# A change to a kernel

A Trainium2 kernel in Tile. Each change is traced through the code before it is run; then its result is given, and at the end why.

## The inputs

The reference program's inputs, by name, type and shape:

~~~text
x: float32 [4, 64, 256, 256]
L0_conv_z: float32 [1, 256, 33]
L0_conv_Xw1: float32 [33, 64]
L0_conv_Xb1: float32 [64]
L0_conv_Xw2: float32 [64, 64]
L0_conv_Xb2: float32 [64]
L0_conv_Xw3: float32 [64, 64]
L0_conv_Xb3: float32 [64]
L0_conv_Xwo: float32 [64, 64]
L0_conv_Xfreq: float32 [1, 64]
L0_conv_Yw1: float32 [33, 64]
L0_conv_Yb1: float32 [64]
L0_conv_Yw2: float32 [64, 64]
L0_conv_Yb2: float32 [64]
L0_conv_Yw3: float32 [64, 64]
L0_conv_Yb3: float32 [64]
L0_conv_Ywo: float32 [64, 64]
L0_conv_Yfreq: float32 [1, 64]
L0_conv_bias: float32 [64]
~~~

## The kernel

This version passes the check below.

~~~python
import math
from contextlib import ExitStack
import concourse.bass as bass
import concourse.tile as tile
from concourse import mybir
from concourse.masks import make_identity
from concourse._compat import with_exitstack
F32 = mybir.dt.float32
AF = mybir.ActivationFunctionType
ALU = mybir.AluOpType
AX = mybir.AxisListType
NB, C, L = 4, 64, 256
P, H2 = 128, 2
EMB, ORDER = 33, 64
PIX = L * L
CG = 8
STEP = 9
NJ = 29
NSAMP = (NB * PIX + STEP - 1) // STEP
EPS = 0.01
N_ITER = 5
GW = P + L
FP = 4096
TP1 = 6.28125
TP2 = 0.001934051513671875
TP3 = 2.0 * math.pi - TP1 - TP2
MAGIC = 12582912.0
@with_exitstack
def conv_whiten_kernel(ctx: ExitStack, tc: tile.TileContext, a: dict, out: bass.AP):
    nc = tc.nc
    x = a["x"]
    const = ctx.enter_context(tc.tile_pool(name="const", bufs=1))
    big = ctx.enter_context(tc.tile_pool(name="big", bufs=3))
    tpool = ctx.enter_context(tc.tile_pool(name="tpool", bufs=2))
    o1pool = ctx.enter_context(tc.tile_pool(name="o1pool", bufs=3))
    ns = ctx.enter_context(tc.tile_pool(name="ns", bufs=2))
    dram = ctx.enter_context(tc.tile_pool(name="dram", bufs=1, space=bass.MemoryType.DRAM))
    psA = ctx.enter_context(tc.tile_pool(name="psA", bufs=3, space=bass.MemoryType.PSUM))
    psB = ctx.enter_context(tc.tile_pool(name="psB", bufs=3, space=bass.MemoryType.PSUM))
    psC = ctx.enter_context(tc.tile_pool(name="psC", bufs=1, space=bass.MemoryType.PSUM))
    y_d = [dram.tile([C, PIX], F32, tag=f"y{n}", name=f"y_d{n}") for n in range(NB)]
    g_d = dram.tile([P, GW], F32, tag="g", name="g_d")
    scratch = big.tile([P, 16, L], F32, tag="out", name="scratch")
    zT = scratch[0:EMB, 0, :]
    nc.sync.dma_start(out=zT, in_=a["zT"])
    w1 = const.tile([EMB, 2 * ORDER], F32, tag="w1", name="w1")
    wbd = [const.tile([P, P], F32, tag=f"wbd{i}", name=f"wbd{i}") for i in range(3)]
    bcol = [const.tile([P, 1], F32, tag=f"bcol{i}", name=f"bcol{i}") for i in range(3)]
    freq = const.tile([P, 1], F32, tag="freq", name="freq")
    for w in wbd:
        nc.gpsimd.memset(w, 0.0)
    for i, f in enumerate("XY"):
        half = slice(i * ORDER, (i + 1) * ORDER)
        nc.sync.dma_start(out=w1[:, half], in_=a[f + "w1"])
        for w, name in zip(wbd, ("w2", "w3", "wo")):
            nc.scalar.dma_start(out=w[half, half], in_=a[f + name])
        for b, name in zip(bcol, ("b1", "b2", "b3")):
            nc.sync.dma_start(out=b[half, :], in_=a[f + name].rearrange("(p o) -> p o", o=1))
        nc.sync.dma_start(out=freq[half, :], in_=a[f + "freq"].rearrange("o p -> p o"))
    decay = scratch[:, 1, :]
    nc.scalar.dma_start(out=decay, in_=a["decay"])
    mask = const.tile([P, NB, H2, STEP], F32, tag="mask", name="mask")
    nc.scalar.dma_start(out=mask, in_=a["mask"])
    bias = const.tile([P, C], F32, tag="bias", name="bias")
    nc.scalar.dma_start(out=bias, in_=a["bias"].partition_broadcast(P))
    def load_x(g, n):
        t = big.tile([P, CG, H2, L], F32, tag="in", name=f"x_{g}_{n}")
        nc.sync.dma_start(
            out=t.rearrange("p c b w -> p (c b) w"),
            in_=x[n, g * CG : (g + 1) * CG].rearrange("c (b p) w -> p (c b) w", p=P),
        )
        return t
    steps = [(g, n) for g in range(C // CG) for n in range(NB)]
    loaded = {s: load_x(*s) for s in steps[:2]}
    ident = const.tile([P, P], F32, tag="ident", name="ident")
    make_identity(nc, ident)
    ones = const.tile([P, P], F32, tag="ones", name="ones")
    nc.gpsimd.memset(ones, 1.0)
    samp = const.tile([P, NB, H2, NJ, C + 1], F32, tag="samp", name="samp")
    nc.gpsimd.memset(samp[:, :, :, :, C : C + 1], 1.0)
    h, wt = zT, w1
    for i in range(3):
        pm = psA.tile([P, H2, L], F32, tag="psA", name=f"pm{i}")
        nc.tensor.matmul(pm[:, 0, :], lhsT=wt, rhs=h, start=True, stop=True)
        arg, k, nxt = (scratch[:, 2 + 3 * i + u, :] for u in range(3))
        nc.vector.tensor_scalar(arg, pm[:, 0, :], bcol[i], freq, ALU.add, ALU.mult)
        nc.vector.tensor_scalar(k, arg, 1.0 / (2.0 * math.pi), MAGIC, ALU.mult, ALU.add)
        nc.vector.tensor_scalar(k, k, MAGIC, None, ALU.subtract)
        for part in (TP1, TP2, TP3):
            nc.vector.scalar_tensor_tensor(arg, k, -part, arg, ALU.mult, ALU.add)
        nc.vector.tensor_scalar(arg, arg, 3.1415925, -3.1415925, ALU.min, ALU.max)
        nc.scalar.activation(nxt, arg, AF.Sin)
        h = nxt
        wt = wbd[i]
    pf = psA.tile([P, H2, L], F32, tag="psA", name="pf")
    nc.tensor.matmul(pf[:, 0, :], lhsT=wt, rhs=h, start=True, stop=True)
    taps = scratch[:, 11:13, :].rearrange("p a w -> p (a w)")[:, 0:GW]
    nc.gpsimd.memset(taps[:, L:GW], 0.0)
    nc.vector.tensor_tensor(taps[:, 0:L], pf[:, 0, :], decay, ALU.mult)
    nc.scalar.dma_start(out=g_d, in_=taps)
    def load_toeplitz(g):
        t = tpool.tile([P, 2, CG, L], F32, tag="toep", name=f"toep_{g}")
        for f in range(2):
            nc.sync.dma_start(
                out=t[:, f],
                in_=bass.AP(
                    tensor=g_d.tensor,
                    offset=g_d.offset + (f * C + g * CG) * GW,
                    ap=[[1, P], [GW, CG], [1, L]],
                ),
            )
        return t
    def toeplitz_product(ps, src, t):
        for m in range(H2):
            cols = slice(m * P, (m + 1) * P)
            nc.tensor.matmul(ps[:, m, :], lhsT=src[:, 0, cols], rhs=t[:, ::-1], start=True, stop=False)
            nc.tensor.matmul(
                ps[:, m, P:L], lhsT=src[:, 1, cols], rhs=t[:, : P - 1 : -1], start=False, stop=True
            )
    def pack_ops(g, n, yt):
        def op(b, s):
            nj = (L - s + STEP - 1) // STEP
            src = yt[:, :, b, s : s + STEP * (nj - 1) + 1 : STEP]
            dst = samp[:, n, b, 0:nj, g * CG : (g + 1) * CG].rearrange("p j c -> p c j")
            m = mask[:, n, b, s : s + 1]
            if s == 0:
                nc.vector.tensor_scalar(dst, src, m, None, ALU.mult)
            else:
                nc.vector.scalar_tensor_tensor(dst, src, m, dst, ALU.mult, ALU.add)
        return [(lambda b=b, s=s: op(b, s)) for b in range(H2) for s in range(STEP)]
    todo = []
    toep = {0: load_toeplitz(0)}
    pending = None
    def second(item):
        g, n, c, xt, yt, o1 = item
        p2 = psB.tile([P, H2, L], F32, tag="psB", name=f"p2_{g}_{n}_{c}")
        toeplitz_product(p2, o1, toep[g][:, 1, c, :])
        ch = g * CG + c
        nc.vector.scalar_tensor_tensor(
            yt[:, c], xt[:, c], bias[:, ch : ch + 1], p2, ALU.mult, ALU.add
        )
        for _ in range(3):
            if todo:
                todo.pop(0)()
        if c == CG - 1:
            nc.gpsimd.dma_start(
                out=y_d[n][g * CG : (g + 1) * CG, :].rearrange(
                    "c (b p w) -> p (c b) w", p=P, w=L
                ),
                in_=yt.rearrange("p c b w -> p (c b) w"),
            )
            todo.extend(pack_ops(g, n, yt))
    for i, (g, n) in enumerate(steps):
        if i + 2 < len(steps):
            loaded[steps[i + 2]] = load_x(*steps[i + 2])
        if n == 1 and g + 1 < C // CG:
            toep[g + 1] = load_toeplitz(g + 1)
        xt = loaded.pop((g, n))
        yt = big.tile([P, CG, H2, L], F32, tag="out", name=f"y_{g}_{n}")
        for c in range(CG):
            p1 = psA.tile([P, H2, L], F32, tag="psA", name=f"p1_{g}_{n}_{c}")
            toeplitz_product(p1, xt[:, c], toep[g][:, 0, c, :])
            o1 = o1pool.tile([P, H2, L], F32, tag="o1", name=f"o1_{g}_{n}_{c}")
            nc.scalar.copy(o1, p1)
            if pending is not None:
                second(pending)
            pending = (g, n, c, xt, yt, o1)
    second(pending)
    for f in todo:
        f()
    pieces = [(n, q) for n in range(NB) for q in range(PIX // 2 // FP)]
    def load_y(n, q):
        t = big.tile([P, FP], F32, tag="in", name=f"yi_{n}_{q}")
        for b in range(2):
            at = b * (PIX // 2) + q * FP
            nc.sync.dma_start(out=t[b * C : (b + 1) * C, :], in_=y_d[n][:, at : at + FP])
        return t
    loaded = {s: load_y(*s) for s in pieces[:2]}
    pc = psC.tile([C, C + 1], F32, tag="psC", name="pc")
    every = [(n, b, j) for n in range(NB) for b in range(H2) for j in range(NJ)]
    for i, (n, b, j) in enumerate(every):
        nc.tensor.matmul(
            pc,
            lhsT=samp[:, n, b, j, 0:C],
            rhs=samp[:, n, b, j, :],
            start=(i == 0),
            stop=(i == len(every) - 1),
        )
    cov = const.tile([C, C + 1], F32, tag="cov", name="cov")
    nc.vector.tensor_scalar(cov, pc, 1.0 / NSAMP, None, ALU.mult)
    twice = const.tile([C, 2, C], F32, tag="twice", name="twice")
    for b in range(2):
        nc.vector.tensor_copy(twice[:, b, :], ident[0:C, 0:C])
    pd = psC.tile([P, C + 1], F32, tag="psD", name="pd")
    nc.tensor.matmul(pd, lhsT=twice.rearrange("p b c -> p (b c)"), rhs=cov, start=True, stop=True)
    A = const.tile([P, P], F32, tag="A", name="A")
    nc.vector.tensor_scalar(A, ident, EPS, None, ALU.mult)
    mean = const.tile([P, 1], F32, tag="mean", name="mean")
    nc.vector.tensor_copy(mean, pd[:, C : C + 1])
    for b in range(2):
        half = slice(b * C, (b + 1) * C)
        nc.vector.tensor_tensor(A[half, half], pd[half, 0:C], A[half, half], ALU.add)
    def root(v, name):
        s0 = ns.tile([P, 1], F32, tag="s0", name=name + "_0")
        nc.scalar.activation(s0, v, AF.Sqrt)
        r = ns.tile([P, 1], F32, tag="rr", name=name + "_r")
        nc.vector.reciprocal(r, s0)
        s1 = ns.tile([P, 1], F32, tag="s1", name=name + "_1")
        nc.vector.scalar_tensor_tensor(s1, v, r, s0, ALU.mult, ALU.add)
        s2 = const.tile([P, 1], F32, tag=name, name=name)
        nc.vector.tensor_scalar(s2, s1, 0.5, None, ALU.mult)
        return s2
    sq = ns.tile([P, P], F32, tag="sq", name="sq")
    nc.vector.tensor_tensor(sq, A, A, ALU.mult)
    rowsum = ns.tile([P, 1], F32, tag="rowsum", name="rowsum")
    nc.vector.tensor_reduce(rowsum, sq, AX.X, ALU.add)
    pn = psC.tile([P, C + 1], F32, tag="psD", name="pn")
    nc.tensor.matmul(pn[:, 0:1], lhsT=ones, rhs=rowsum, start=True, stop=True)
    ssq = ns.tile([P, 1], F32, tag="ssq", name="ssq")
    nc.vector.tensor_scalar(ssq, pn[:, 0:1], 0.5, None, ALU.mult)
    norm = root(ssq, "norm")
    rnorm = ns.tile([P, 1], F32, tag="rnorm", name="rnorm")
    nc.vector.reciprocal(rnorm, norm)
    snorm = root(norm, "snorm")
    rsnorm = ns.tile([P, 1], F32, tag="rsnorm", name="rsnorm")
    nc.vector.reciprocal(rsnorm, snorm)
    i15 = const.tile([P, P], F32, tag="i15", name="i15")
    nc.vector.tensor_scalar(i15, ident, 1.5, None, ALU.mult)
    def product(lhsT, rhs, name):
        p = psA.tile([P, rhs.shape[1]], F32, tag="psA", name=name)
        nc.tensor.matmul(p, lhsT=lhsT, rhs=rhs, start=True, stop=True)
        return p
    def keep(p, name, tag):
        t = ns.tile([P, P], F32, tag=tag, name=name)
        nc.vector.tensor_copy(t, p)
        return t
    Y = ns.tile([P, P], F32, tag="Y", name="Y0")
    nc.vector.tensor_scalar(Y, A, rnorm, None, ALU.mult)
    Z = None
    for it in range(N_ITER):
        ZY = Y if Z is None else product(Z, Y, f"ZY{it}")
        T = ns.tile([P, P], F32, tag="T", name=f"T{it}")
        nc.vector.scalar_tensor_tensor(T, ZY, -0.5, i15, ALU.mult, ALU.add)
        newZ = T if Z is None else keep(product(T, Z, f"TZ{it}"), f"Z{it}", "Z")
        if it < N_ITER - 1:
            Y = keep(product(Y, T, f"YT{it}"), f"Y{it + 1}", "Y")
        Z = newZ
    W = const.tile([P, P], F32, tag="W", name="W")
    nc.vector.tensor_scalar(W, Z, rsnorm, None, ALU.mult)
    shift = const.tile([P, 1], F32, tag="shift", name="shift")
    nc.vector.tensor_scalar(shift, product(W, mean, "pw"), -1.0, None, ALU.mult)
    for i, (n, q) in enumerate(pieces):
        if i + 2 < len(pieces):
            loaded[pieces[i + 2]] = load_y(*pieces[i + 2])
        yt = loaded.pop((n, q))
        ot = big.tile([P, FP], F32, tag="out", name=f"o_{n}_{q}")
        for u in range(FP // 512):
            cols = slice(u * 512, (u + 1) * 512)
            pool, tag = ((psA, "psA"), (psB, "psB"))[u % 2]
            po = pool.tile([P, 512], F32, tag=tag, name=f"po_{n}_{q}_{u}")
            nc.tensor.matmul(po, lhsT=W, rhs=yt[:, cols], start=True, stop=True)
            if u % 2 == 0:
                nc.scalar.activation(ot[:, cols], po, AF.Identity, bias=shift)
            else:
                nc.vector.tensor_scalar(ot[:, cols], po, shift, None, ALU.add)
        o = out[n].rearrange("c h w -> c (h w)")
        for b in range(2):
            at = b * (PIX // 2) + q * FP
            nc.gpsimd.dma_start(out=o[:, at : at + FP], in_=ot[b * C : (b + 1) * C, :])
def _constants():
    import numpy as np
    t = np.linspace(0.0, 1.0, L).astype(np.float32)
    lo, hi = math.log(0.01) / 1.5, math.log(0.01) / 0.3
    deltas = np.linspace(lo, hi, C).astype(np.float32)
    d = np.exp(-(t[None, :] * np.abs(deltas)[:, None]).astype(np.float64))
    decay = np.concatenate([d / (2 * L), d])[:, ::-1].astype(np.float32)
    p, n, b, s = np.ogrid[0:P, 0:NB, 0:H2, 0:STEP]
    mask = ((n * PIX + (b * P + p) * L + s) % STEP == 0).astype(np.float32)
    return {"decay": decay, "mask": mask}
_MLP = [f + k for f in "XY" for k in ("w1", "b1", "w2", "b2", "w3", "b3", "wo", "freq")]
def kernel(**inputs):
    import numpy as np
    import concourse.bacc as bacc
    from concourse.bass_utils import run_bass_kernel_spmd
    given = {"x": inputs["x"], "zT": np.asarray(inputs["L0_conv_z"])[0, ::-1].T}
    for k in _MLP + ["bias"]:
        given[k] = inputs["L0_conv_" + k]
    given.update(_constants())
    nc = bacc.Bacc("TRN2", target_bir_lowering=False, num_devices=1)
    arrays, aps = {}, {}
    for k, v in given.items():
        v = np.ascontiguousarray(v)
        arrays[f"in_{k}_dram"] = v
        aps[k] = nc.dram_tensor(
            f"in_{k}_dram", v.shape, mybir.dt.from_np(v.dtype), kind="ExternalInput"
        ).ap()
    out = nc.dram_tensor("out_0_dram", (NB, C, L, L), F32, kind="ExternalOutput").ap()
    with tile.TileContext(nc) as tc:
        conv_whiten_kernel(tc, aps, out)
    r = run_bass_kernel_spmd(nc, [arrays], core_ids=[0])
    return r.results[0]["out_0_dram"]
~~~

## The check

Each version is built for the chip and then run in the instruction-level simulator with its race detector on. The run must end, and the outputs must be finite and agree with the reference within bounds. A version can fail by a data race, a semaphore race, a deadlock, NaN or inf, wrong values, a read of memory that it has not written, or a refusal by the build. The simulator fills memory that was never written with NaN and refuses most reads of bytes that still belong to an earlier tile. Tile gives a tile its slot at its first write; tiles of one tag take their slots in the order in which the code first writes them, while other ready work may be reordered; a deadlock over slots is found when the kernel is built.

## Change 1, to the kernel above

~~~diff
--- before.py
+++ after.py
@@ -6,14 +6,17 @@
 from concourse.masks import make_identity
 from concourse._compat import with_exitstack
 F32 = mybir.dt.float32
+I32 = mybir.dt.int32
 AF = mybir.ActivationFunctionType
 ALU = mybir.AluOpType
 AX = mybir.AxisListType
+FENCE = mybir.DependencyInfo(mybir.DependencyClass.Sync, mybir.DependencyReason.ANTI)
 NB, C, L = 4, 64, 256
 P, H2 = 128, 2
 EMB, ORDER = 33, 64
 PIX = L * L
 CG = 8
+HP = P // 2
 STEP = 9
 NJ = 29
 NSAMP = (NB * PIX + STEP - 1) // STEP
@@ -32,19 +35,24 @@
     const = ctx.enter_context(tc.tile_pool(name="const", bufs=1))
     big = ctx.enter_context(tc.tile_pool(name="big", bufs=3))
     tpool = ctx.enter_context(tc.tile_pool(name="tpool", bufs=2))
-    o1pool = ctx.enter_context(tc.tile_pool(name="o1pool", bufs=3))
+    o1pool = ctx.enter_context(tc.tile_pool(name="o1pool", bufs=6))
     ns = ctx.enter_context(tc.tile_pool(name="ns", bufs=2))
     dram = ctx.enter_context(tc.tile_pool(name="dram", bufs=1, space=bass.MemoryType.DRAM))
-    psA = ctx.enter_context(tc.tile_pool(name="psA", bufs=3, space=bass.MemoryType.PSUM))
-    psB = ctx.enter_context(tc.tile_pool(name="psB", bufs=3, space=bass.MemoryType.PSUM))
+    psA = ctx.enter_context(tc.tile_pool(name="psA", bufs=1, space=bass.MemoryType.PSUM))
     psC = ctx.enter_context(tc.tile_pool(name="psC", bufs=1, space=bass.MemoryType.PSUM))
+    banks = [0]
+    def bank():
+        banks[0] += 1
+        return banks[0] % 7
+    def psum(j, shape, name):
+        return psA.tile(shape, F32, tag=f"psA{j}", name=name)
     y_d = [dram.tile([C, PIX], F32, tag=f"y{n}", name=f"y_d{n}") for n in range(NB)]
     g_d = dram.tile([P, GW], F32, tag="g", name="g_d")
     scratch = big.tile([P, 16, L], F32, tag="out", name="scratch")
     zT = scratch[0:EMB, 0, :]
     nc.sync.dma_start(out=zT, in_=a["zT"])
-    w1 = const.tile([EMB, 2 * ORDER], F32, tag="w1", name="w1")
-    wbd = [const.tile([P, P], F32, tag=f"wbd{i}", name=f"wbd{i}") for i in range(3)]
+    w1 = scratch[0:EMB, 13, 0:P]
+    wbd = [scratch[:, 13, P:L], scratch[:, 14, 0:P], scratch[:, 14, P:L]]
     bcol = [const.tile([P, 1], F32, tag=f"bcol{i}", name=f"bcol{i}") for i in range(3)]
     freq = const.tile([P, 1], F32, tag="freq", name="freq")
     for w in wbd:
@@ -59,16 +67,21 @@
         nc.sync.dma_start(out=freq[half, :], in_=a[f + "freq"].rearrange("o p -> p o"))
     decay = scratch[:, 1, :]
     nc.scalar.dma_start(out=decay, in_=a["decay"])
-    mask = const.tile([P, NB, H2, STEP], F32, tag="mask", name="mask")
-    nc.scalar.dma_start(out=mask, in_=a["mask"])
+    mask_in = const.tile([P, NB, H2, STEP], I32, tag="mask", name="mask_in")
+    nc.scalar.dma_start(out=mask_in, in_=a["mask"])
+    mask = psC.tile([P, NB, H2, STEP], I32, tag="mask", name="mask")
+    nc.vector.tensor_copy(mask, mask_in)
     bias = const.tile([P, C], F32, tag="bias", name="bias")
     nc.scalar.dma_start(out=bias, in_=a["bias"].partition_broadcast(P))
+    def halves(images, tile_):
+        rows = images.rearrange("c (b p w) -> p (c b) w", p=P, w=L)
+        parts = tile_.rearrange("p c b w -> p (c b) w")
+        return [(rows[HP:], parts[:HP]), (rows[:HP], parts[HP:])]
     def load_x(g, n):
         t = big.tile([P, CG, H2, L], F32, tag="in", name=f"x_{g}_{n}")
-        nc.sync.dma_start(
-            out=t.rearrange("p c b w -> p (c b) w"),
-            in_=x[n, g * CG : (g + 1) * CG].rearrange("c (b p) w -> p (c b) w", p=P),
-        )
+        images = x[n, g * CG : (g + 1) * CG].rearrange("c h w -> c (h w)")
+        for d, s in halves(images, t):
+            nc.sync.dma_start(out=s, in_=d)
         return t
     steps = [(g, n) for g in range(C // CG) for n in range(NB)]
     loaded = {s: load_x(*s) for s in steps[:2]}
@@ -78,9 +91,10 @@
     nc.gpsimd.memset(ones, 1.0)
     samp = const.tile([P, NB, H2, NJ, C + 1], F32, tag="samp", name="samp")
     nc.gpsimd.memset(samp[:, :, :, :, C : C + 1], 1.0)
+    nc.gpsimd.memset(samp[:, :, :, NJ - 1, 0:C], 0.0)
     h, wt = zT, w1
     for i in range(3):
-        pm = psA.tile([P, H2, L], F32, tag="psA", name=f"pm{i}")
+        pm = psum(bank(), [P, H2, L], f"pm{i}")
         nc.tensor.matmul(pm[:, 0, :], lhsT=wt, rhs=h, start=True, stop=True)
         arg, k, nxt = (scratch[:, 2 + 3 * i + u, :] for u in range(3))
         nc.vector.tensor_scalar(arg, pm[:, 0, :], bcol[i], freq, ALU.add, ALU.mult)
@@ -92,7 +106,7 @@
         nc.scalar.activation(nxt, arg, AF.Sin)
         h = nxt
         wt = wbd[i]
-    pf = psA.tile([P, H2, L], F32, tag="psA", name="pf")
+    pf = psum(bank(), [P, H2, L], "pf")
     nc.tensor.matmul(pf[:, 0, :], lhsT=wt, rhs=h, start=True, stop=True)
     taps = scratch[:, 11:13, :].rearrange("p a w -> p (a w)")[:, 0:GW]
     nc.gpsimd.memset(taps[:, L:GW], 0.0)
@@ -101,71 +115,104 @@
     def load_toeplitz(g):
         t = tpool.tile([P, 2, CG, L], F32, tag="toep", name=f"toep_{g}")
         for f in range(2):
-            nc.sync.dma_start(
-                out=t[:, f],
-                in_=bass.AP(
-                    tensor=g_d.tensor,
-                    offset=g_d.offset + (f * C + g * CG) * GW,
-                    ap=[[1, P], [GW, CG], [1, L]],
-                ),
-            )
+            for half in range(2):
+                nc.sync.dma_start(
+                    out=t[half * HP : (half + 1) * HP, f],
+                    in_=bass.AP(
+                        tensor=g_d.tensor,
+                        offset=g_d.offset + (f * C + g * CG) * GW,
+                        ap=[[1, HP], [GW, CG], [1, L]],
+                    ),
+                )
         return t
-    def toeplitz_product(ps, src, t):
-        for m in range(H2):
-            cols = slice(m * P, (m + 1) * P)
-            nc.tensor.matmul(ps[:, m, :], lhsT=src[:, 0, cols], rhs=t[:, ::-1], start=True, stop=False)
-            nc.tensor.matmul(
-                ps[:, m, P:L], lhsT=src[:, 1, cols], rhs=t[:, : P - 1 : -1], start=False, stop=True
-            )
+    def toeplitz_products(units):
+        sums = {}
+        last = {}
+        for k in range(L // HP):
+            for u, unit in enumerate(units):
+                for r in range(2):
+                    if unit[r] is not None and k == 0:
+                        sums[u, r] = psum(unit[r][0], [P, H2, L], unit[r][1])
+                for m in range(H2):
+                    for low in range(2):
+                        r = (k + low + 1) % 2
+                        if unit[r] is None:
+                            continue
+                        _, _, src, t = unit[r]
+                        parts = slice(low * HP, (low + 1) * HP)
+                        stop = HP * k - 1 if k else None
+                        mm = nc.tensor.matmul(
+                            sums[u, r][:, m, HP * k : L],
+                            lhsT=src[parts, k // 2, m * P : (m + 1) * P],
+                            rhs=t[parts, : stop : -1] if k else t[parts, ::-1],
+                            start=(k == 0 and m == 0),
+                            stop=(k == L // HP - 1 and m == H2 - 1),
+                            skip_group_check=True,
+                        )
+                        if m == 0 and k > 0:
+                            tc.add_manual_dep(mm.ins, last[u, r], FENCE, reason="row tile")
+                        last[u, r] = mm.ins.name
+        return sums
     def pack_ops(g, n, yt):
-        def op(b, s):
+        def op(s):
             nj = (L - s + STEP - 1) // STEP
-            src = yt[:, :, b, s : s + STEP * (nj - 1) + 1 : STEP]
-            dst = samp[:, n, b, 0:nj, g * CG : (g + 1) * CG].rearrange("p j c -> p c j")
-            m = mask[:, n, b, s : s + 1]
-            if s == 0:
-                nc.vector.tensor_scalar(dst, src, m, None, ALU.mult)
-            else:
-                nc.vector.scalar_tensor_tensor(dst, src, m, dst, ALU.mult, ALU.add)
-        return [(lambda b=b, s=s: op(b, s)) for b in range(H2) for s in range(STEP)]
+            src = yt[:, :, :, s : s + STEP * (nj - 1) + 1 : STEP].rearrange("p c b j -> p b j c")
+            dst = samp[:, n, :, 0:nj, g * CG : (g + 1) * CG]
+            m = mask[:, n, :, s : s + 1].unsqueeze(3).to_broadcast([P, H2, nj, CG])
+            nc.vector.copy_predicated(dst, m, src)
+        return [(lambda s=s: op(s)) for s in range(STEP)]
     todo = []
     toep = {0: load_toeplitz(0)}
-    pending = None
-    def second(item):
-        g, n, c, xt, yt, o1 = item
-        p2 = psB.tile([P, H2, L], F32, tag="psB", name=f"p2_{g}_{n}_{c}")
-        toeplitz_product(p2, o1, toep[g][:, 1, c, :])
-        ch = g * CG + c
-        nc.vector.scalar_tensor_tensor(
-            yt[:, c], xt[:, c], bias[:, ch : ch + 1], p2, ALU.mult, ALU.add
-        )
-        for _ in range(3):
-            if todo:
-                todo.pop(0)()
-        if c == CG - 1:
-            nc.gpsimd.dma_start(
-                out=y_d[n][g * CG : (g + 1) * CG, :].rearrange(
-                    "c (b p w) -> p (c b) w", p=P, w=L
-                ),
-                in_=yt.rearrange("p c b w -> p (c b) w"),
-            )
-            todo.extend(pack_ops(g, n, yt))
-    for i, (g, n) in enumerate(steps):
-        if i + 2 < len(steps):
-            loaded[steps[i + 2]] = load_x(*steps[i + 2])
-        if n == 1 and g + 1 < C // CG:
-            toep[g + 1] = load_toeplitz(g + 1)
-        xt = loaded.pop((g, n))
-        yt = big.tile([P, CG, H2, L], F32, tag="out", name=f"y_{g}_{n}")
-        for c in range(CG):
-            p1 = psA.tile([P, H2, L], F32, tag="psA", name=f"p1_{g}_{n}_{c}")
-            toeplitz_product(p1, xt[:, c], toep[g][:, 0, c, :])
-            o1 = o1pool.tile([P, H2, L], F32, tag="o1", name=f"o1_{g}_{n}_{c}")
-            nc.scalar.copy(o1, p1)
-            if pending is not None:
-                second(pending)
-            pending = (g, n, c, xt, yt, o1)
-    second(pending)
+    pending = []
+    def group(first, second):
+        units = [[None, None] for _ in range(2)]
+        for u in range(2):
+            if second is not None:
+                g, n, c, _, _, o1s = second
+                units[u][1] = (bank(), f"p2_{g}_{n}_{c + u}", o1s[u], toep[g][:, 1, c + u, :])
+            if first is not None:
+                g, n, c, xt, _, _ = first
+                units[u][0] = (bank(), f"p1_{g}_{n}_{c + u}", xt[:, c + u], toep[g][:, 0, c + u, :])
+        sums = toeplitz_products(units)
+        for u in range(2):
+            if first is not None:
+                g, n, c, _, _, o1s = first
+                o1 = o1pool.tile([P, H2, L], F32, tag="o1", name=f"o1_{g}_{n}_{c + u}")
+                for half in range(2):
+                    nc.scalar.copy(
+                        o1.rearrange("p b (e w) -> p b e w", e=2)[:, :, half],
+                        sums[u, 0].rearrange("p b (e w) -> p b e w", e=2)[:, :, 1 - half],
+                    )
+                o1s.append(o1)
+            if second is not None:
+                g, n, c, xt, yt, _ = second
+                ch = g * CG + c + u
+                nc.vector.scalar_tensor_tensor(
+                    yt[:, c + u], xt[:, c + u], bias[:, ch : ch + 1], sums[u, 1],
+                    ALU.mult, ALU.add,
+                )
+        if second is not None:
+            for _ in range(3):
+                if todo:
+                    todo.pop(0)()
+            if c == CG - 2:
+                for d, s in halves(y_d[n][g * CG : (g + 1) * CG, :], yt):
+                    nc.gpsimd.dma_start(out=d, in_=s)
+                todo.extend(pack_ops(g, n, yt))
+    with tc.manual_schedule(engines={mybir.EngineType.PE}):
+        for i, (g, n) in enumerate(steps):
+            if i + 2 < len(steps):
+                loaded[steps[i + 2]] = load_x(*steps[i + 2])
+            if n == 1 and g + 1 < C // CG:
+                toep[g + 1] = load_toeplitz(g + 1)
+            xt = loaded.pop((g, n))
+            yt = big.tile([P, CG, H2, L], F32, tag="out", name=f"y_{g}_{n}")
+            for c in range(0, CG, 2):
+                item = (g, n, c, xt, yt, [])
+                group(item, pending.pop(0) if len(pending) == 2 else None)
+                pending.append(item)
+        for item in pending:
+            group(None, item)
     for f in todo:
         f()
     pieces = [(n, q) for n in range(NB) for q in range(PIX // 2 // FP)]
@@ -176,7 +223,7 @@
             nc.sync.dma_start(out=t[b * C : (b + 1) * C, :], in_=y_d[n][:, at : at + FP])
         return t
     loaded = {s: load_y(*s) for s in pieces[:2]}
-    pc = psC.tile([C, C + 1], F32, tag="psC", name="pc")
+    pc = psum(bank(), [C, C + 1], "pc")
     every = [(n, b, j) for n in range(NB) for b in range(H2) for j in range(NJ)]
     for i, (n, b, j) in enumerate(every):
         nc.tensor.matmul(
@@ -191,7 +238,7 @@
     twice = const.tile([C, 2, C], F32, tag="twice", name="twice")
     for b in range(2):
         nc.vector.tensor_copy(twice[:, b, :], ident[0:C, 0:C])
-    pd = psC.tile([P, C + 1], F32, tag="psD", name="pd")
+    pd = psum(bank(), [P, C + 1], "pd")
     nc.tensor.matmul(pd, lhsT=twice.rearrange("p b c -> p (b c)"), rhs=cov, start=True, stop=True)
     A = const.tile([P, P], F32, tag="A", name="A")
     nc.vector.tensor_scalar(A, ident, EPS, None, ALU.mult)
@@ -214,7 +261,7 @@
     nc.vector.tensor_tensor(sq, A, A, ALU.mult)
     rowsum = ns.tile([P, 1], F32, tag="rowsum", name="rowsum")
     nc.vector.tensor_reduce(rowsum, sq, AX.X, ALU.add)
-    pn = psC.tile([P, C + 1], F32, tag="psD", name="pn")
+    pn = psum(bank(), [P, C + 1], "pn")
     nc.tensor.matmul(pn[:, 0:1], lhsT=ones, rhs=rowsum, start=True, stop=True)
     ssq = ns.tile([P, 1], F32, tag="ssq", name="ssq")
     nc.vector.tensor_scalar(ssq, pn[:, 0:1], 0.5, None, ALU.mult)
@@ -227,7 +274,7 @@
     i15 = const.tile([P, P], F32, tag="i15", name="i15")
     nc.vector.tensor_scalar(i15, ident, 1.5, None, ALU.mult)
     def product(lhsT, rhs, name):
-        p = psA.tile([P, rhs.shape[1]], F32, tag="psA", name=name)
+        p = psum(bank(), [P, rhs.shape[1]], name)
         nc.tensor.matmul(p, lhsT=lhsT, rhs=rhs, start=True, stop=True)
         return p
     def keep(p, name, tag):
@@ -256,8 +303,7 @@
         ot = big.tile([P, FP], F32, tag="out", name=f"o_{n}_{q}")
         for u in range(FP // 512):
             cols = slice(u * 512, (u + 1) * 512)
-            pool, tag = ((psA, "psA"), (psB, "psB"))[u % 2]
-            po = pool.tile([P, 512], F32, tag=tag, name=f"po_{n}_{q}_{u}")
+            po = psum(bank(), [P, 512], f"po_{n}_{q}_{u}")
             nc.tensor.matmul(po, lhsT=W, rhs=yt[:, cols], start=True, stop=True)
             if u % 2 == 0:
                 nc.scalar.activation(ot[:, cols], po, AF.Identity, bias=shift)
@@ -275,7 +321,8 @@
     d = np.exp(-(t[None, :] * np.abs(deltas)[:, None]).astype(np.float64))
     decay = np.concatenate([d / (2 * L), d])[:, ::-1].astype(np.float32)
     p, n, b, s = np.ogrid[0:P, 0:NB, 0:H2, 0:STEP]
-    mask = ((n * PIX + (b * P + p) * L + s) % STEP == 0).astype(np.float32)
+    row = b * P + (p + HP) % P
+    mask = ((n * PIX + row * L + s) % STEP == 0).astype(np.int32)
     return {"decay": decay, "mask": mask}
 _MLP = [f + k for f in "XY" for k in ("w1", "b1", "w2", "b2", "w3", "b3", "wo", "freq")]
 def kernel(**inputs):
~~~

### Trace

1. The hunks in diff order.
 - New `I32`, `FENCE`, `HP = 64`.
 - `o1pool` goes from 3 to 6 buffers. `psA`/`psB` become seven one-buffer tags `psA0..6`, rotated by `bank()`.
 - `w1` and `wbd` move into `scratch` rows 13 and 14.
 - The mask becomes int32, copied to PSUM in `psC`.
 - `halves` and `load_x` swap the 64-row halves.
 - `samp` column `NJ-1` is zeroed.
 - `load_toeplitz` loads the same 64 rows into both partition halves.
 - `toeplitz_products` uses K=64 row tiles with a fence. `pack_ops` uses `copy_predicated`.
 - `group` replaces `second`, works two channels at a time, and copies `o1` in two swapped pieces. The PE is manually scheduled.
 - `pc`, `pd`, `pn`, `product` and `po` take `psum(bank(), ...)`. The constant mask gets `row = b * P + (p + HP) % P`.

2. SBUF space is near the limit, so it is added in bytes.
 - `big`: 2 tags × 3 × 16384 = 98304. `tpool`: 32768. `samp`: 4·2·29·65·4 = 60320. `o1`: 6 × 2048 = 12288. Sum 203680.
 - Remaining `const`: mask 288, bias 256, six 512-byte matrices 3072, cov about 288, eight small columns at 32 = 256; together 4160.
 - `ns`: 4 × 512 × 2 = 4096, plus 7 × 32 × 2 = 448.
 - Total 212384. The Trainium skill's SBUF page gives about 208 KiB usable. It fits by about 450 bytes.

3. PSUM: does the bank count fit? `[P, 2, 256]` F32 is 2048 bytes, one bank; seven tags and the mask (288 bytes, padded to a bank) make eight. Fits exactly.

4. Weights in `scratch`: `w1` is `[0:EMB, 13, 0:P]`, and `wbd` takes `13, P:L` and both halves of 14. The MLP uses rows 2 to 10 and the taps 11 to 12. Nothing overlaps, and memset and DMA write each before its matmul.

5. Mask operand: `nc.vector.copy_predicated(dst, m, src)` has one PSUM input (int32, VectorE-written, 4-byte) and SBUF data, all starting at partition 0. The limit of one PSUM tensor input holds. Are all `samp` slots written? Each row and b has exactly one s in 0..8 with mask 1. For s ≤ 3, nj = 29; for s ≥ 4, nj = 28, and slot 28 keeps the memset zero. Slots 0..27 are always covered. Closed.

6. Do two row tiles write one bank at once? `r = (k + low + 1) % 2`: at k=0, low=0 serves r=1 and low=1 serves r=0; at k=1 they exchange. Each (u, r) has its own bank among four consecutive values mod 7. Where a bank passes to the other row tile, m=0 and k>0, `tc.add_manual_dep(mm.ins, last[u, r], FENCE, ...)` names the sum's previous matmul (k-1, m=1) with a Sync dependency. The m=1 matmul uses the same row tile behind m=0, and matmuls start and complete in program order. The hazard that the Trainium skill's PSUM page describes for different row tiles is closed by that line.

7. Accumulation bits: only k=0, m=0 has `start`, clearing the whole bank's bits. m=1 at k=0 then finds clear bits and overwrites; k=1, 2, 3 add over columns 64k..255, already written. The last, k=3, m=1, stops. Correct under the zero-region rule.

8. Toeplitz values: `t[half*64+p, f, c, j] = g[p+j]`. For k=1, `t[parts, :63:-1]` gives j = 255..64 into columns 64..255, so output column 64+i gets tap i−p for row 64+p. For k=3, 64 columns. Right, provided that `src` supplies row block k in order.

9. Row order of `src`. For x, `rows[HP:]` goes to partitions 0..63, so partition p holds row b·128 + (p+64)%128. At k=0, r=0 takes low=1, partitions 64..127, rows 0..63: right. At k=1, low=0, rows 64..127: right. For `o1`, r=1 takes low=0 at k=0, partitions 0..63, natural w order; `o1`'s partition is the image column, unpermuted. Right.

10. Slots: a group with first item i reads `o1` of i−2 and writes `o1` of i; items i−2, i−1, i hold six tiles, equal to `bufs=6`. The last two items drain through `group(None, item)`. `load_x` for step i+2 needs the slot of step i−1, whose last readers run in the first two groups of step i and do not need that load. `toep[g+1]` at n=1 waits for `toep[g-1]`, last read in n=0. No cycle.

11. The second product's output rows. Its `lhsT` is `o1[parts, k//2, m*P:(m+1)*P]`, so output partition p of block m is whatever image row sits in `o1` column m·128+p. The add `yt[:, c+u] = xt*bias + sums[u, 1]` pairs that with x row m·128 + (p+64)%128. Does the copy deliver that permutation? `sums[u, 0].rearrange("p b (e w) -> p b e w", e=2)` splits L = 256 into e=2 and w=128. `[:, :, half]` receives `[:, :, 1 - half]`, so `o1` columns 0..127 get rows 128..255, and columns 128..255 get rows 0..127. What is needed is an exchange of 64-column halves inside each 128 block.

12. With numbers: m=0, p=0 needs row 64. `o1` column 0 holds p1 column 128, so row 128's convolution is added to row 64 of `xt*bias`. m=1, p=0 needs row 192 and gets row 0. Could a later line undo it? `sums` columns are natural by step 8; `halves` stores partition 0, b=0 to row 64; the mask also takes partition 0 as row 64. Nothing reverses it, so every row of every channel carries another row's convolution. All values stay finite, with no unwritten byte read.

13. Tail: `pc`, `pd`, `pn`, `product` and `po` each take one bank at first write, at most 2048 bytes. Seven rotating tags leave room, since each reader follows its writer. Closed.

14. Weighing: space, banks, fence, bits and slots close in the printed lines. The wrong column swap acts on every schedule and shifts the convolution term relative to the `x*bias` term and to the stored row. The forecast is a run that ends with finite outputs differing from the reference.

Verdict before the run: it gives wrong values (chance of passing: 4 in 100).

### Result

The version failed with a data race.

~~~text
PsumBankConflict: PSUM bank conflict (core 0): PE WRITE(p1_0_0_0_177) and the earlier PE WRITE(p1_0_0_0_177) both use PSUM bank 4, partitions 0-31, and nothing orders them: the earlier instruction is PE instruction #6 and engine PE is only synchronized with PE instructions through #4. PSUM collision: two Tensor Engine matmuls from different row tiles (stationary operands at SBUF partitions 64 and 0, tiling mode 64x128) write the same PSUM bank quadrant (partitions 0-127 and 0-127) without ordering. The PE array runs different row tiles of one tiling mode concurrently; on trn2 this is NRT error 1004 (PSUM_COLLISION) at 4 or more fp32 columns per matmul and silently wrong sums at 1-2 columns.
Prior Instruction I-179 :  PE Matmult out=[dt.float32@p1_0_0_0_177_set+256:[[512, 128], [1, 256]]] in=[dt.float32@toep_0_166_set+262399:[[4096, 64], [-1, 256]], dt.float32@x_0_0_115_set+262272:[[4096, 64], [1, 128]]] start_tensor_calc=False stop_tensor_calc=False tile_size=(64, 128) tile_position=(64, 0) 
Current Instruction I-183 :  PE Matmult wait:S[DMAHW1_49]>=64 out=[dt.float32@p1_0_0_0_177_set+64:[[512, 128], [1, 192]]] in=[dt.float32@toep_0_166_set+255:[[4096, 64], [-1, 192]], dt.float32@x_0_0_115_set:[[4096, 64], [1, 128]]] start_tensor_calc=False stop_tensor_calc=False tile_size=(64, 128) tile_position=(0, 0) 
~~~

## Trying a fix

The message names two writes of `p1_0_0_0`: I-179 (`k=0`, `m=1`, row tile 64, columns 256 on) and I-183 (`k=1`, `m=0`, row tile 0, column 64 on). PE #6 is I-179, after four MLP matmuls and `m=0`. I-183 waits only for a DMA; #4 is `pf`. So `add_manual_dep` on `last[u, r]` was reached but gave no PE wait. Likely the `ANTI` reason in `FENCE` lets queue order satisfy the same-engine edge, which does not order row tiles. This repair is to supply a completion wait; a `DATA` reason should ask for one and covers every fence. Separately, as steps 11 and 12 found, the `o1` copy swaps 128-column halves where each 128 block needs its 64-column halves exchanged; that is mended too.

~~~diff
--- before.py
+++ after.py
@@ -11,5 +11,5 @@
 ALU = mybir.AluOpType
 AX = mybir.AxisListType
-FENCE = mybir.DependencyInfo(mybir.DependencyClass.Sync, mybir.DependencyReason.ANTI)
+FENCE = mybir.DependencyInfo(mybir.DependencyClass.Sync, mybir.DependencyReason.DATA)
 NB, C, L = 4, 64, 256
 P, H2 = 128, 2
@@ -181,6 +181,6 @@
                 for half in range(2):
                     nc.scalar.copy(
-                        o1.rearrange("p b (e w) -> p b e w", e=2)[:, :, half],
-                        sums[u, 0].rearrange("p b (e w) -> p b e w", e=2)[:, :, 1 - half],
+                        o1.rearrange("p b (m e w) -> p b m e w", m=H2, e=2)[:, :, :, half],
+                        sums[u, 0].rearrange("p b (m e w) -> p b m e w", m=H2, e=2)[:, :, :, 1 - half],
                     )
                 o1s.append(o1)
~~~

A `DATA` edge should make each `m=0`, `k>0` matmul wait for the sum's previous matmul, and `m=1` follows on the same row tile. The new copy puts row 64 in `o1` column 0 and row 0 in column 64, matching `xt`, the store and the mask. Its views have four dimensions with 64-element runs; no tile or byte is added. The main risk is that the same-engine wait is still dropped whatever the reason, since that rule is inferred. Chance of passing: 77 in 100.

The patched version failed with a data race.

~~~text
PsumBankConflict: PSUM bank conflict (core 0): PE WRITE(p1_0_0_0_177) and the earlier PE WRITE(p1_0_0_0_177) both use PSUM bank 4, partitions 0-31, and nothing orders them: the earlier instruction is PE instruction #6 and engine PE is only synchronized with PE instructions through #4. PSUM collision: two Tensor Engine matmuls from different row tiles (stationary operands at SBUF partitions 64 and 0, tiling mode 64x128) write the same PSUM bank quadrant (partitions 0-127 and 0-127) without ordering. The PE array runs different row tiles of one tiling mode concurrently; on trn2 this is NRT error 1004 (PSUM_COLLISION) at 4 or more fp32 columns per matmul and silently wrong sums at 1-2 columns. Order the two with a semaphore wait, or put them on different banks. (neuron-cc's scheduler fences such pairs, in a pass concourse does not run; Tile serializes the accesses to each PSUM bank.)
[cut]
~~~

### A second try, on top of the first

The message is unchanged, so the first try's cause was wrong about the reason: `DATA` gives no wait either. PE stays synchronized only through #4, while #6, the `k=0`, `m=1` write from row tile 64, is followed in bank 4 by the `k=1`, `m=0` write from row tile 0. Why the edge yields no wait is likely that Tile takes PE's own queue order as enough, whatever the edge says. A repair must not rest on that edge. For one `r`, `low` depends only on the parity of `k`, so each sum can have two banks, one for `k` 0 and 2, one for 1 and 3, each with a single row tile. A unit of two sums then takes four of seven banks and is evacuated before the next unit. VectorE adds the odd bank from column 64 on.

~~~diff
--- before.py
+++ after.py
@@ -11,5 +11,4 @@
 ALU = mybir.AluOpType
 AX = mybir.AxisListType
-FENCE = mybir.DependencyInfo(mybir.DependencyClass.Sync, mybir.DependencyReason.DATA)
 NB, C, L = 4, 64, 256
 P, H2 = 128, 2
@@ -126,31 +125,26 @@
                 )
         return t
-    def toeplitz_products(units):
+    def toeplitz_products(unit):
         sums = {}
-        last = {}
         for k in range(L // HP):
-            for u, unit in enumerate(units):
-                for r in range(2):
-                    if unit[r] is not None and k == 0:
-                        sums[u, r] = psum(unit[r][0], [P, H2, L], unit[r][1])
-                for m in range(H2):
-                    for low in range(2):
-                        r = (k + low + 1) % 2
-                        if unit[r] is None:
-                            continue
-                        _, _, src, t = unit[r]
-                        parts = slice(low * HP, (low + 1) * HP)
-                        stop = HP * k - 1 if k else None
-                        mm = nc.tensor.matmul(
-                            sums[u, r][:, m, HP * k : L],
-                            lhsT=src[parts, k // 2, m * P : (m + 1) * P],
-                            rhs=t[parts, : stop : -1] if k else t[parts, ::-1],
-                            start=(k == 0 and m == 0),
-                            stop=(k == L // HP - 1 and m == H2 - 1),
-                            skip_group_check=True,
-                        )
-                        if m == 0 and k > 0:
-                            tc.add_manual_dep(mm.ins, last[u, r], FENCE, reason="row tile")
-                        last[u, r] = mm.ins.name
+            for r in range(2):
+                if unit[r] is not None and k < 2:
+                    sums[r, k] = psum(bank(), [P, H2, L], f"{unit[r][0]}_{k}")
+            for m in range(H2):
+                for low in range(2):
+                    r = (k + low + 1) % 2
+                    if unit[r] is None:
+                        continue
+                    _, src, t = unit[r]
+                    parts = slice(low * HP, (low + 1) * HP)
+                    stop = HP * k - 1 if k else None
+                    nc.tensor.matmul(
+                        sums[r, k % 2][:, m, HP * k : L],
+                        lhsT=src[parts, k // 2, m * P : (m + 1) * P],
+                        rhs=t[parts, : stop : -1] if k else t[parts, ::-1],
+                        start=(k < 2 and m == 0),
+                        stop=(k >= 2 and m == H2 - 1),
+                        skip_group_check=True,
+                    )
         return sums
     def pack_ops(g, n, yt):
@@ -170,18 +164,22 @@
             if second is not None:
                 g, n, c, _, _, o1s = second
-                units[u][1] = (bank(), f"p2_{g}_{n}_{c + u}", o1s[u], toep[g][:, 1, c + u, :])
+                units[u][1] = (f"p2_{g}_{n}_{c + u}", o1s[u], toep[g][:, 1, c + u, :])
             if first is not None:
                 g, n, c, xt, _, _ = first
-                units[u][0] = (bank(), f"p1_{g}_{n}_{c + u}", xt[:, c + u], toep[g][:, 0, c + u, :])
-        sums = toeplitz_products(units)
+                units[u][0] = (f"p1_{g}_{n}_{c + u}", xt[:, c + u], toep[g][:, 0, c + u, :])
         for u in range(2):
+            sums = toeplitz_products(units[u])
             if first is not None:
                 g, n, c, _, _, o1s = first
                 o1 = o1pool.tile([P, H2, L], F32, tag="o1", name=f"o1_{g}_{n}_{c + u}")
+                ov, even, odd = (
+                    v.rearrange("p b (m e w) -> p b m e w", m=H2, e=2)
+                    for v in (o1, sums[0, 0], sums[0, 1])
+                )
                 for half in range(2):
-                    nc.scalar.copy(
-                        o1.rearrange("p b (m e w) -> p b m e w", m=H2, e=2)[:, :, :, half],
-                        sums[u, 0].rearrange("p b (m e w) -> p b m e w", m=H2, e=2)[:, :, :, 1 - half],
-                    )
+                    nc.scalar.copy(ov[:, :, :, half], even[:, :, :, 1 - half])
+                for half in range(2):
+                    dst = ov[:, :, half:, half]
+                    nc.vector.tensor_tensor(dst, odd[:, :, half:, 1 - half], dst, ALU.add)
                 o1s.append(o1)
             if second is not None:
@@ -189,7 +187,9 @@
                 ch = g * CG + c + u
                 nc.vector.scalar_tensor_tensor(
-                    yt[:, c + u], xt[:, c + u], bias[:, ch : ch + 1], sums[u, 1],
+                    yt[:, c + u], xt[:, c + u], bias[:, ch : ch + 1], sums[1, 0],
                     ALU.mult, ALU.add,
                 )
+                tail = yt[:, c + u, :, HP:]
+                nc.vector.tensor_tensor(tail, sums[1, 1][:, :, HP:], tail, ALU.add)
         if second is not None:
             for _ in range(3):
~~~

Each bank now sees one row tile between its first write and its readers, and a later tenant waits for those readers, so the conflict has no pair left. Even banks cover all columns at `k=0`; odd banks cover columns 64 to 255, which are all that is read. Each add has one PSUM input, and no SBUF tile is added. Risks are the schedule with four banks per unit and the partitioned views, neither yet run to the end; both look sound. Chance of passing: 84 in 100.

The patched version passed the check.

The pass confirms that one row tile per bank removes the conflict without a PE-to-PE wait; the patched version was not run on a chip. It is a cure: no bank changes row tile before its readers are done. It gives up the single bank per sum and the interleaving of two channels within each `k`, and adds VectorE additions. The column mend first reached a value comparison here, and never alone.

## Why change 1 failed

The deciding rule comes from the message and the Trainium skill's PSUM page: software must synchronize different row tiles that use one bank. Between two TensorE accesses to one bank of one tile, Tile's own edge gives queue order only. The first try shows that changing the reason of the edge from `ANTI` to `DATA` does not alter that. Before the change, each `toeplitz_product` matmul took all 128 partitions, so its bank saw one row tile.

The second fault has its own rule. The column order of `lhsT` sets the row order of the product, so `o1` must carry the order of `xt`: an exchange of 64-column halves inside each 128 block.

The fault could also show on a chip. When two row tiles write one bank together, the page reports error 1004 at four or more columns, and these write 256 and 192. Whether this pair would overlap in time on a chip was not run.

The trace in hindsight. Step 6 went wrong. It closed the bank hand-over with "names the sum's previous matmul (k-1, m=1) with a Sync dependency" and assumed that a dependency between two PE instructions becomes a semaphore wait. Matmuls do start and complete in program order, but that does not keep two row tiles from writing together. In the kernel before the change every matmul's operands start at partition 0, hence no second row tile in any bank.

Steps 11 and 12 stand by arithmetic: the 128-column swap misplaces rows. The patched version exchanges 64-column pieces with `(m e w)`, `m=H2, e=2`. The wrong swap was never run without the race. Step 14 repeats the error of step 6 when it lists the fence as closed, and its forecast of a run that ends was wrong: the race stopped the run first.

To carry over. When matmuls from different row tiles of one tiling mode write one PSUM bank on the same partitions, check that each change of row tile has a semaphore wait for the earlier matmul, for instance through another engine, or an explicit drain, or give each row tile its own bank. A dependency naming two TensorE instructions may leave queue order only.
